# A change to a kernel

A Trainium2 kernel in Tile for eight cores. Each change is traced through the code before it is run; then its result is given, and at the end why.

## The inputs

From the reference program:

~~~python
kernel_name = 'mk_conv_preact_d1_conv_nchw64_01a86f'
~~~

The reference program's inputs, by name, type and shape, before any split over the cores:

~~~text
x: bfloat16 [2048, 64, 16, 16]
L0_conv_w_up: bfloat16 [64, 64, 4, 4]
L0_conv_b_up: bfloat16 [64]
L0_conv_w_left: bfloat16 [64, 64, 4, 4]
L0_conv_b_left: bfloat16 [64]
L0_conv_w_right: bfloat16 [64, 64, 4, 4]
L0_conv_b_right: bfloat16 [64]
~~~

## The kernel

This version passes the check below.

~~~python
import numpy as np
import concourse.bass as bass
from concourse import mybir
from concourse.libnrt import PhysicalAddress, logical_to_physical_core_id, get_dma_mask_from_physical
F32 = mybir.dt.float32
BF16 = mybir.dt.bfloat16
ACT = mybir.ActivationFunctionType
OP = mybir.AluOpType
ET = mybir.EngineType
N_ARMS = 128
ROUNDS = [2, 3, 3, 4, 5, 6, 6] + [8] * 14
OWN = 8
SMALL = 7
SLOTS = 4
STREAMS = 3
PF = 5
XBUFS = 7
WARM = {1: 3, 2: 8, 3: 5, 4: 5, 5: 5}
EARLY = (1, 2, 3, 4, 5)
PER = sum(ROUNDS)
PER0 = sum(ROUNDS[:OWN])
assert 7 * PER + PER0 == 1024
TAPS = {
    "up": [(0, 0), (0, 1), (1, 1), (2, 1), (2, 2)],
    "left": [(1, 1), (2, 0), (2, 1), (2, 2), (3, 1)],
    "right": [(1, 1), (2, 1), (2, 2), (2, 3), (3, 3)],
}
CONVS = ["up", "left", "right"]
ORDER = (1, 0, 2)
ORG = {"up": (0, 0), "left": (1, 0), "right": (1, 1)}
def out_mask():
    m = np.ones((16, 16), np.uint8)
    for i in range(9):
        m[i, 7 + i : 16] = 0
    for i in range(7):
        m[9 + i, 0 : i + 1] = 0
    m[0, 4:7] = 0
    m[1, 6:8] = 0
    for i, j in [(2, 8), (3, 9), (6, 12), (7, 13), (8, 14), (9, 14), (10, 14), (11, 15)]:
        m[i, j] = 0
    m[13:, 14:] = 0
    m[15, 13] = 0
    m[15, 7:9] = 0
    for i, j in [(13, 5), (14, 6), (8, 0), (9, 1), (7, 0), (3, 0)]:
        m[i, j] = 0
    m[0:3, 0:2] = 0
    m[0, 2] = 0
    return m
WRAPS = [
    (108, 120, [(13, -11, 2), (37, 37, 4)]),
    (139, 127, [(74, 74, 2)]),
    (23, 239, [(234, -198, 2), (20, 20, 4)]),
    (21, 249, [(247, -209, 2), (17, 17, 4)]),
    (82, 298, [(176, -256, 2)]),
    (73, 301, [(194, -262, 2)]),
]
def input_shard_spec():
    return {}
def view(ap, off, dims):
    return bass.AP(ap.tensor, ap.offset + off, [ap.ap[0], *dims])
class Arm:
    def __init__(self, arm):
        self.rank = arm.logical % 8
        base = arm.logical - self.rank
        phys = [logical_to_physical_core_id(base + q, arm.node_id_4) for q in range(8)]
        masks = [get_dma_mask_from_physical(phys[q], phys[0]) for q in range(8)]
        root = PhysicalAddress.from_phys(phys[0], node_id=arm.node_id_4)
        self.to_root = dict(pid=root.pnc, routing_id=root.rid, dma_engine_mask=masks[self.rank])
        self.incs = [bin(m).count("1") for m in masks]
def kernel(tc, ins, outs):
    nc = tc.nc
    x, out = ins["x"], outs[0]
    xv = x[:, :, :, :].rearrange("(j b) c h w -> (b c) j (h w)", b=2)
    ov = out[:, :, :, :].rearrange("(j b) c h w -> (b c) j (h w)", b=2)
    import ml_dtypes
    eye = nc.inline_tensor(np.eye(128, dtype=ml_dtypes.bfloat16), name="eye")
    mask = np.stack([out_mask()[ORG[n][0] :: 2, ORG[n][1] :: 2].flatten() for n in CONVS])
    mask = nc.inline_tensor(np.broadcast_to(mask[None], (128, 3, 64)).copy(), name="mask")
    R = len(ROUNDS)
    offs = [sum(ROUNDS[:k]) for k in range(R)]
    owns = [p if k < OWN else 0 for k, p in enumerate(ROUNDS)]
    def at(r, k, n=1):
        o = 7 * offs[k] + sum(owns[:k]) + (owns[k] + (r - 1) * ROUNDS[k] if r else 0)
        return slice(o, o + n * ROUNDS[k])
    with (
        tc.sbuf_pool(name="const", bufs=1) as cp,
        tc.sbuf_pool(name="xp", bufs=1) as xp,
        tc.sbuf_pool(name="recv", bufs=SLOTS) as rp,
        tc.sbuf_pool(name="small", bufs=4) as sp,
        tc.psum_pool(name="ps", bufs=2) as pp,
        tc.psum_pool(name="pst", bufs=1) as pt,
    ):
        scratch = rp.tile([128, 7 * 2048], BF16, name="recv")
        wsb = scratch[0:64, : 3 * 2048].rearrange("o (v f) -> o v f", v=3)
        bsb = cp.tile([128, 3, 2, 64], BF16, name="bsb")
        eyesb = cp.tile([128, 128], BF16, name="eyesb")
        msb = cp.tile([128, 3, 64], mybir.dt.uint8, name="msb")
        wl = cp.tile([128, 3, 5, 128], BF16, name="wl")
        ones = cp.tile([128, 512], BF16, name="ones")
        zeros = cp.tile([128, 512], BF16, name="zeros")
        warm = cp.tile([1, 1], F32, name="warm")
        eps = cp.tile([128, 1], F32, name="eps")
        ys = [cp.tile([128, 8, 18, 18], BF16, name=f"y{i}") for i in range(3)]
        xbuf = [xp.tile([128, 8, 256], BF16, name=f"xt{i}") for i in range(XBUFS)]
        xts = [cp.tile([128, P, 256], BF16, name=f"xs{k}") for k, P in enumerate(ROUNDS[:SMALL])]
        xts += [xbuf[i % XBUFS] for i in range(R - SMALL)]
        def load_w(eng, v):
            wd = ins["L0_conv_w_" + CONVS[v]][:, :, :, :].rearrange("o c h w -> o (c h w)")
            eng.dma_start(
                out=wsb[:, v].rearrange("o (b f) -> o b f", b=2),
                in_=bass.AP(wd.tensor, wd.offset, [wd.ap[0], [0, 2], wd.ap[1]]),
            )
        with tc.manual_schedule(engines={ET.SP}):
            for arm in tc.SwitchCoreId([ET.SP], n=N_ARMS):
                nc.sync.dma_start(out=xts[0][:], in_=xv[:, at(arm.logical % 8, 0)])
            nc.sync.dma_start(out=eyesb[:], in_=eye[:])
            load_w(nc.sync, 1)
            load_w(nc.sync, 0)
            load_w(nc.sync, 2)
            for arm in tc.SwitchCoreId([ET.SP], n=N_ARMS):
                for k in range(1, PF):
                    nc.sync.dma_start(out=xts[k][:], in_=xv[:, at(arm.logical % 8, k)])
        nc.gpsimd.dma_start(out=msb[:], in_=mask[:])
        for y, j in [(ys[1], 0), (ys[2], 0), (ys[0], 2)]:
            nc.gpsimd.memset(view(y[:], j * 324, [[324, 8 - j], [17 * 18, 2], [1, 18]]), 0.0)
            nc.gpsimd.memset(view(y[:], j * 324, [[324, 8 - j], [18, 18], [17, 2]]), 0.0)
        def prepare():
            nc.vector.memset(bsb[:], 0.0)
            for v, n in enumerate(CONVS):
                bd = ins["L0_conv_b_" + n][:]
                nc.scalar.dma_start(out=bsb[0:1, v], in_=bass.AP(bd.tensor, bd.offset, [[0, 1], [0, 2], bd.ap[0]]))
            nc.vector.memset(zeros[:], 0.0)
            nc.vector.memset(ones[:], 1.0)
            nc.vector.memset(warm[:], 1.0)
            nc.vector.memset(eps[:], 1e-5)
            nc.scalar.activation(out=warm[:], in_=warm[:], func=ACT.Sqrt)
            nc.vector.memset(view(ys[0][:], 0, [[324, 2], [17 * 18, 2], [1, 18]]), 0.0)
            nc.vector.memset(wl[0:64, :, :, 64:128], 0.0)
            nc.vector.memset(view(ys[0][:], 0, [[324, 2], [18, 18], [17, 2]]), 0.0)
            nc.vector.memset(wl[64:128, :, :, 0:64], 0.0)
        def warmup(n):
            for _ in range(n):
                nc.tensor.matmul(heat[:], zeros[:, :128], zeros[:], start=True, stop=True)
        def weights(v):
            wps = pp.tile([128, 5, 64], BF16, name="wps", tag=f"cv{v}")
            for t, (a, b) in enumerate(TAPS[CONVS[v]]):
                src = view(wsb, v * 2048 + a * 4 + b, [[16, 128]])
                nc.tensor.transpose(wps[:, t], src, eyesb[0:64, 0:64])
            for p in (0, 64):
                half = (slice(p, p + 64), v, slice(None), slice(p, p + 64))
                if v:
                    nc.scalar.copy(wl[half], wps[p : p + 64])
                else:
                    nc.vector.tensor_copy(wl[half], wps[p : p + 64])
        def stats(k):
            P, xt = ROUNDS[k], xts[k]
            st = sp.tile([128, 8, 2, 6], F32, name="st")
            return st, [lambda j=j: nc.vector.bn_stats(out=st[:, j, 0], in_=xt[:, j]) for j in range(P)]
        def moments(k, st):
            P = ROUNDS[k]
            mv = sp.tile([128, 8, 2], F32, name="mv")
            sd = sp.tile([128, 8], F32, name="sd")
            rstd = sp.tile([128, 8], F32, name="rstd")
            nmr = sp.tile([128, 8], F32, name="nmr")
            mean, var = mv[:, :P, 0], mv[:, :P, 1]
            sd, rstd, nmr = sd[:, :P], rstd[:, :P], nmr[:, :P]
            stt = nc.vector.scalar_tensor_tensor
            swap = [i ^ 1 for i in range(32)]
            before = [
                lambda: nc.vector.stream_shuffle(out=st[:, :P, 1], in_=st[:, :P, 0], mask=swap),
                *(lambda j=j: nc.vector.bn_aggr(out=mv[:, j], in_=st[:, j]) for j in range(P)),
            ]
            sqrt = lambda: nc.scalar.activation(out=sd, in_=var, func=ACT.Sqrt, bias=eps[:])
            after = [
                lambda: nc.vector.reciprocal(rstd, sd),
                lambda: stt(out=nmr, in0=mean, scalar=-1.0, in1=rstd, op0=OP.mult, op1=OP.mult),
            ]
            return (rstd, nmr), before, sqrt, after
        def weave(one, two):
            for i in range(max(len(one), len(two))):
                for steps in (one, two):
                    if i < len(steps):
                        steps[i]()
        def normalize(k, rstd, nmr):
            P, xt, y = ROUNDS[k], xts[k], ys[k % 3]
            def one(j):
                y_j = y[:, j, 1:17, 1:17]
                x_j = xt[:, j].rearrange("p (h w) -> p h w", h=16)
                a, b = rstd[:, j : j + 1], nmr[:, j : j + 1]
                if k == 0 or (k, j) == (1, 0):
                    nc.vector.tensor_scalar(out=y_j, in0=x_j, scalar1=a, scalar2=b, op0=OP.mult, op1=OP.add)
                else:
                    nc.scalar.activation(out=y_j, in_=x_j, func=ACT.Identity, bias=b, scale=a)
            return [lambda j=j: one(j) for j in range(P)]
        def wraps(k):
            P, y = ROUNDS[k], ys[k % 3]
            for i, (d, s, dims) in enumerate(WRAPS):
                copy = nc.vector.tensor_copy if k < 2 and i % 2 else nc.scalar.copy
                copy(
                    view(y[:], d, [[324, P], *([a, n] for a, _, n in dims)]),
                    view(y[:], s, [[324, P], *([b, n] for _, b, n in dims)]),
                )
        def starts(k):
            P, xt = ROUNDS[k], xts[k]
            pss = []
            for v, n in enumerate(CONVS):
                ps = pp.tile([128, 8, 8, 8], F32, name="cps", tag=f"cv{v}")
                pss.append(ps)
                r0, c0 = ORG[n]
                xo = view(xt[:], r0 * 16 + c0, [[256, P], [32, 8], [2, 8]])
                nc.tensor.matmul(ps[:, :P], eyesb[:], xo, start=True, stop=False)
                nc.tensor.matmul(
                    ps[:, :P], bsb[:, v].rearrange("a b o -> a (b o)"), ones[:, : P * 64], start=False, stop=False
                )
            return pss
        def taps(k, pss):
            P, y = ROUNDS[k], ys[k % 3]
            for v in ORDER:
                for t, (a, b) in enumerate(TAPS[CONVS[v]]):
                    rhs = view(y[:], a * 18 + b, [[324, P], [36, 8], [2, 8]])
                    nc.tensor.matmul(pss[v][:, :P], wl[:, v, t], rhs, start=False, stop=t == 4)
        def adds(k, pss):
            P, xt = ROUNDS[k], xts[k]
            steps = []
            for v in ORDER:
                r0, c0 = ORG[CONVS[v]]
                xo = view(xt[:], r0 * 16 + c0, [[256, P], [32, 8], [2, 8]])
                m = view(msb[:], v * 64, [[0, P], [8, 8], [1, 8]])
                steps.append(lambda xo=xo, m=m, ps=pss[v]: nc.vector.copy_predicated(xo, m, ps[:, :P]))
            return steps
        def exchange(k):
            P, xt, f = ROUNDS[k], xts[k], k + PF
            recv = rp.tile([128, 7 * 2048], BF16, name="recv")
            with tc.collective(
                replica_groups=[list(range(8))],
                shared_outs=[recv[:]],
                sems=2,
                alternate_barrier_sems=True,
                stream=f"s{k % STREAMS}",
            ) as cc:
                for arm in tc.SwitchCoreId([ET.Pool, ET.SP], n=N_ARMS):
                    me = Arm(arm)
                    r = me.rank
                    if r:
                        send = cc.remote_dma(
                            recv[:, (r - 1) * P * 256 : r * P * 256],
                            xt[:, :P].rearrange("p j f -> p (j f)"),
                            remote_sem=cc.sems[r // 4],
                            **me.to_root,
                        )
                        if f < R:
                            with tc.issue_after(send.ins):
                                nc.gpsimd.dma_start(out=xts[f][:, : ROUNDS[f]], in_=xv[:, at(r, f)])
                    else:
                        if OWN <= f < SMALL + XBUFS:
                            nc.gpsimd.memset(xts[f][:], 0.0)
                        cc.wait_entry_barrier(synchronizes=[recv[:]])
                        if k < OWN:
                            nc.sync.dma_start(out=ov[:, at(0, k)], in_=xt[:, :P])
                        if k == 0:
                            for g in range(PF, OWN):
                                nc.sync.dma_start(out=xts[g][:], in_=xv[:, at(0, g)])
                        for sem, q, n in [(cc.sems[0], 1, 3), (cc.sems[1], 4, 4)]:
                            src = recv[:, (q - 1) * P * 256 : (q - 1 + n) * P * 256]
                            cc.wait_inc(sem, sum(me.incs[q : q + n]), acquire=[src])
                            nc.sync.dma_start(
                                out=ov[:, at(q, k, n)], in_=src.rearrange("p (j f) -> p j f", f=256)
                            )
        heat = pt.tile([128, 512], F32, name="heat")
        with tc.manual_schedule(engines={ET.PE, ET.DVE, ET.Activation}):
            prepare()
            warmup(8)
            st = {k: stats(k) for k in range(R)}
            mo = {}
            def bn(k):
                return st[k][1] if k < R else []
            def before(k):
                mo[k] = moments(k, st[k][0])
                return mo[k][1]
            weave(bn(0), [])
            weave(before(0), [])
            mo[0][2]()
            weights(1)
            weave(mo[0][3], [])
            warmup(1)
            weave(normalize(0, *mo[0][0]), [])
            wraps(0)
            weights(0)
            pss = starts(0)
            warmup(1)
            weights(2)
            taps(0, pss)
            weave(bn(1), [])
            weave(before(1), adds(0, pss))
            mo[1][2]()
            weave(bn(2)[:1], [])
            weave(mo[1][3], [])
            pss = starts(1)
            warmup(10)
            exchange(0)
            add = []
            for k in range(R):
                norm = normalize(k + 1, *mo[k + 1][0]) if k + 1 < R else []
                if k + 2 < R:
                    next_bn = bn(k + 3)
                    steps = before(k + 2)
                    _, _, sqrt, after = mo[k + 2]
                    if k == 0:
                        weave(norm, [])
                        weave(bn(2)[1:], [])
                        weave(steps, next_bn[:1])
                        wraps(k + 1)
                        sqrt()
                        weave(next_bn[1:3], [])
                        weave(after, next_bn[3:])
                    elif k in EARLY:
                        weave(steps, add)
                        weave(norm, [])
                        wraps(k + 1)
                        sqrt()
                        weave(next_bn[:1], [])
                        weave(after, next_bn[1:])
                    else:
                        n = len(next_bn) // 2
                        weave(steps, next_bn[:n])
                        weave(norm[:3], [])
                        sqrt()
                        weave(norm[3:], [])
                        wraps(k + 1)
                        weave(next_bn[n : n + 1], [])
                        weave(after, [])
                        weave(add, next_bn[n + 1 :])
                else:
                    weave(norm, [])
                    if norm:
                        wraps(k + 1)
                    weave(add, [])
                if k:
                    exchange(k)
                if k + 1 < R:
                    if k:
                        pss = starts(k + 1)
                    taps(k + 1, pss)
                    add = adds(k + 1, pss)
                warmup(WARM.get(k + 1, 0))
~~~

## The check

Each version is built for the chip and then run in the instruction-level simulator with its race detector on. The run must end, and the outputs must be finite and agree with the reference within bounds. A version can fail by a data race, a semaphore race, a deadlock, NaN or inf, wrong values, a read of memory that it has not written, or a refusal by the build. The simulator fills memory that was never written with NaN and refuses most reads of bytes that still belong to an earlier tile. Tile gives a tile its slot at its first write; tiles of one tag take their slots in the order in which the code first writes them, while other ready work may be reordered; a deadlock over slots is found when the kernel is built.

## Change 1, to the kernel above

~~~diff
--- before.py
+++ after.py
@@ -91,7 +91,7 @@
         tc.psum_pool(name="pst", bufs=1) as pt,
     ):
         scratch = rp.tile([128, 7 * 2048], BF16, name="recv")
-        wsb = scratch[0:64, : 3 * 2048].rearrange("o (v f) -> o v f", v=3)
+        wsb = scratch[0:64, : 3 * 1024].rearrange("o (v f) -> o v f", v=3)
         bsb = cp.tile([128, 3, 2, 64], BF16, name="bsb")
         eyesb = cp.tile([128, 128], BF16, name="eyesb")
         msb = cp.tile([128, 3, 64], mybir.dt.uint8, name="msb")
@@ -106,10 +106,7 @@
         xts += [xbuf[i % XBUFS] for i in range(R - SMALL)]
         def load_w(eng, v):
             wd = ins["L0_conv_w_" + CONVS[v]][:, :, :, :].rearrange("o c h w -> o (c h w)")
-            eng.dma_start(
-                out=wsb[:, v].rearrange("o (b f) -> o b f", b=2),
-                in_=bass.AP(wd.tensor, wd.offset, [wd.ap[0], [0, 2], wd.ap[1]]),
-            )
+            eng.dma_start(out=wsb[:, v], in_=wd)
         with tc.manual_schedule(engines={ET.SP}):
             for arm in tc.SwitchCoreId([ET.SP], n=N_ARMS):
                 nc.sync.dma_start(out=xts[0][:], in_=xv[:, at(arm.logical % 8, 0)])
@@ -120,15 +117,16 @@
             for arm in tc.SwitchCoreId([ET.SP], n=N_ARMS):
                 for k in range(1, PF):
                     nc.sync.dma_start(out=xts[k][:], in_=xv[:, at(arm.logical % 8, k)])
+        with tc.manual_schedule(engines={ET.Pool}):
+            nc.gpsimd.memset(bsb[:], 0.0)
+            for v, n in enumerate(CONVS):
+                bd = ins["L0_conv_b_" + n][:]
+                nc.gpsimd.dma_start(out=bsb[0:1, v], in_=bass.AP(bd.tensor, bd.offset, [[0, 1], [0, 2], bd.ap[0]]))
         nc.gpsimd.dma_start(out=msb[:], in_=mask[:])
         for y, j in [(ys[1], 0), (ys[2], 0), (ys[0], 2)]:
             nc.gpsimd.memset(view(y[:], j * 324, [[324, 8 - j], [17 * 18, 2], [1, 18]]), 0.0)
             nc.gpsimd.memset(view(y[:], j * 324, [[324, 8 - j], [18, 18], [17, 2]]), 0.0)
         def prepare():
-            nc.vector.memset(bsb[:], 0.0)
-            for v, n in enumerate(CONVS):
-                bd = ins["L0_conv_b_" + n][:]
-                nc.scalar.dma_start(out=bsb[0:1, v], in_=bass.AP(bd.tensor, bd.offset, [[0, 1], [0, 2], bd.ap[0]]))
             nc.vector.memset(zeros[:], 0.0)
             nc.vector.memset(ones[:], 1.0)
             nc.vector.memset(warm[:], 1.0)
@@ -144,8 +142,9 @@
         def weights(v):
             wps = pp.tile([128, 5, 64], BF16, name="wps", tag=f"cv{v}")
             for t, (a, b) in enumerate(TAPS[CONVS[v]]):
-                src = view(wsb, v * 2048 + a * 4 + b, [[16, 128]])
-                nc.tensor.transpose(wps[:, t], src, eyesb[0:64, 0:64])
+                src = view(wsb, v * 1024 + a * 4 + b, [[16, 64]])
+                for p in (0, 64):
+                    nc.tensor.transpose(wps[p : p + 64, t], src, eyesb[0:64, 0:64])
             for p in (0, 64):
                 half = (slice(p, p + 64), v, slice(None), slice(p, p + 64))
                 if v:
@@ -209,16 +208,20 @@
                 r0, c0 = ORG[n]
                 xo = view(xt[:], r0 * 16 + c0, [[256, P], [32, 8], [2, 8]])
                 nc.tensor.matmul(ps[:, :P], eyesb[:], xo, start=True, stop=False)
-                nc.tensor.matmul(
-                    ps[:, :P], bsb[:, v].rearrange("a b o -> a (b o)"), ones[:, : P * 64], start=False, stop=False
-                )
+                if k:
+                    bias(k, v, ps, False)
             return pss
+        def bias(k, v, ps, stop):
+            rows = ones[:, : ROUNDS[k] * 64]
+            nc.tensor.matmul(ps[:, : ROUNDS[k]], bsb[:, v].rearrange("a b o -> a (b o)"), rows, start=False, stop=stop)
         def taps(k, pss):
             P, y = ROUNDS[k], ys[k % 3]
             for v in ORDER:
                 for t, (a, b) in enumerate(TAPS[CONVS[v]]):
                     rhs = view(y[:], a * 18 + b, [[324, P], [36, 8], [2, 8]])
-                    nc.tensor.matmul(pss[v][:, :P], wl[:, v, t], rhs, start=False, stop=t == 4)
+                    nc.tensor.matmul(pss[v][:, :P], wl[:, v, t], rhs, start=False, stop=k > 0 and t == 4)
+                if k == 0:
+                    bias(k, v, pss[v], True)
         def adds(k, pss):
             P, xt = ROUNDS[k], xts[k]
             steps = []
~~~

### Trace

1. Hunks, in order.
   - `wsb` shrinks from 3*2048 to 3*1024 columns of `scratch` (tag `recv`).
   - `load_w` becomes one plain DMA of `wd` into `wsb[:, v]`, with no doubling.
   - The `bsb` memset and the three bias DMAs move from DVE and the ACT queue in `prepare` to Pool, under `manual_schedule(engines={ET.Pool})`.
   - `weights` uses a v stride of 1024, 64 columns per source, and two transposes per tap, into `wps[0:64, t]` and `wps[64:128, t]`.
   - `starts` issues the bias matmul only for k > 0. A new function `bias(k, v, ps, stop)` issues it, and for k = 0 `taps` calls it last with `stop=True`. The tap stop flag becomes `k > 0 and t == 4`.

2. Weight load. `wd` is o by (c h w). The old transpose stepped 16 over 128 columns in 2048, which is two copies of 1024, so c = 64 with 16 values each. The new `wsb[:, v]` is [64, 1024] and so is `wd`. All 64 rows and columns 0..3071 are written by v = 1, 0, 2 on SP. No reader touches columns past 3071. Both sides are bf16, since the old HWDGE load of the same tensor had no cast and the Trainium skill ties casting DMAs to GpSimd. Shapes and dtypes agree.

3. Transpose source. `view(wsb, v * 1024 + a * 4 + b, [[16, 64]])` has, for v = 0 and tap (0,0), offset 0 and last element 63*16 = 1008. For v = 2 and tap (3,1) (were it that conv; "right" reaches (3,3) = 15), the offset is 2048 + 15 = 2063 and the last element 2063 + 1008 = 3071, the final written column. For v = 1 and tap (2,0) the span is 1024 + 8 = 1032 to 2040, within the second block. `view` keeps `wsb`'s partition step and its 64 partitions. Every byte read was written by that v's DMA, and Tile orders the read after it.

4. Transpose output. The input is [64 o, 64 c] and the identity `eyesb[0:64, 0:64]`, so the output is [64 c, 64 o]. `wps[p : p + 64, t]` is [64, 64]. Could p = 64 be illegal for the array? Input partitions start at 0, which is row position 0; output starts at 64, which is column position 64. A start at 64 is permitted for column tiling, and 64 columns from 64 fit in 128. Output dtype is bf16 like the input. Legal operands.

5. Bf16 transposes write slots in pairs as 4-byte words. Each output is a unit-step run of 64 (even) starting at byte 128*t within `wps`, so every pair is an aligned word. A transpose clears has_written bits of its bank in the quadrants it writes, but overwrites without accumulating; the p = 64 one never alters data in partitions 0..63. Taps t = 0..4 take bytes 0..639 of one 2 KiB bank. All ten transposes land apart.

6. Does `wl` get the same contents? Formerly partitions 64..127 of `wps` held c of the second copy; now they hold the same c from the second transpose. The copies `wl[half] <- wps[p : p + 64]` are unchanged, and they write the diagonal blocks, with the off-diagonal zeros from DVE in `prepare`. Equal values.

7. Can ACT copy `wps[0:64]` while PE still writes `wps[64:128, 4]`, a bank conflict? The copy p = 0 depends on its own half's last transpose, and the p = 64 transpose of t = 4 comes after that on PE. Tile serialises same-bank pairs of two engines within a tensor, so the copy waits. Even without that, they are different quadrants, which the Trainium skill reports as clean. The two halves' transposes share a row position, so the row-tile conflict does not arise either. No collision.

8. Bias on Pool. `nc.gpsimd.memset(bsb[:], 0.0)` covers 128 x 384 bf16; then the three DMAs write `bsb[0:1, v]`, [1, 2, 64] from `[[0, 1], [0, 2], bd.ap[0]]`. Does a DMA beat the memset over row 0? The accesses overlap, so Tile gives the DMA a wait on the memset. Queue order is not what is relied on. SWDGE accepts a plain copy and SBUF targets. The data waits of the removed DVE memset and ACT DMAs were only about `bsb`; `prepare`'s other memsets touch `zeros`, `ones`, `warm`, `eps`, `ys`, `wl`. Every PE reader of `bsb` still follows the DMAs in trace order, since the Pool block precedes `prepare` and all matmuls.

9. Pool neighbours: after the DMAs come the `msb` load and the `ys` memsets, none of which wait on PE, DVE or ACT. The first `exchange(0)` comes later. Nothing in the new block waits on a later instruction, so no cycle opens.

10. Accumulation, k = 0. Per v: `starts(0)` issues the identity matmul with `start=True, stop=False`; `taps(0)` adds five with stop False (`0 > 0` is False); `bias(0, v, pss[v], True)` closes. Shapes: `ps[:, :2]` is 128 columns, `ones[:, :128]` 128 rows; `bsb[:, v]` flattens to 128. `ones` is written by DVE in `prepare`. Seven matmuls, the bias once.

11. k = 1: `starts(1)` runs identity and `bias(1, v, ps, False)`; taps stop at t == 4. k = 20 is the same with P = 8, 512 columns, one bank. k = 0 therefore does not double the bias and no round loses it. `bias` is defined after `starts` but before any call, so the name resolves.

12. Does anything clear k = 0's bits between `starts(0)` and the bias? Between them PE runs `warmup(1)` into `heat` and `weights(2)`. The cv2 writes come in order: `cps` of `starts(0)` takes one slot, `wps` of `weights(2)` the other. Each tile is its own bank: 2*3 + 1 = 7 of 8. So the transposes' clears fall in another bank. `adds(0)` reads `pss[v]` and is traced after `taps(0, pss)`, so it waits for the bias too.

13. Slots: order of first writes under cv0, cv1, cv2 is unchanged, as is that of `recv` (scratch first). The scratch tile is still read last by `weights(2)`, so `recv` reuse waits as before its reads end. fp32 order of one addition changes only rounding.

14. Weighing: no step left a fault. The riskiest new access is the transpose into `wps[64:128, t]`, closed by `wps[p : p + 64, t]` starting at partition 64 with a 64x64 block and aligned pairs. Next is Pool's bias load, closed by the overlap of memset and DMA on `bsb`. The forecast is that this version passes.

Verdict before the run: it passes the check (chance of passing: 88 in 100).

### Result

The version passed the check.

## Why change 1 passed

A near version was refused by the build:

~~~text
AssertionError: matmul: the stationary operand (lhsT) lowers to [[14336, 64], [0, 2], [16, 64]], which must be a [K, M] pattern with exactly one free dimension (got 3 dims including the partition dim); slice or rearrange lhsT so its free dims merge (the compiler back end: "RHS AP can only have one free dimension")
~~~

From that version to this one:

~~~diff
--- before.py
+++ after.py
@@ -143,6 +143,7 @@
             wps = pp.tile([128, 5, 64], BF16, name="wps", tag=f"cv{v}")
             for t, (a, b) in enumerate(TAPS[CONVS[v]]):
-                src = view(wsb, v * 1024 + a * 4 + b, [[0, 2], [16, 64]])
-                nc.tensor.transpose(wps[:, t], src, eyesb[0:64, 0:64])
+                src = view(wsb, v * 1024 + a * 4 + b, [[16, 64]])
+                for p in (0, 64):
+                    nc.tensor.transpose(wps[p : p + 64, t], src, eyesb[0:64, 0:64])
             for p in (0, 64):
                 half = (slice(p, p + 64), v, slice(None), slice(p, p + 64))
~~~

The change halves the weight load, so each weight now sits in `wsb` once and both halves of `wps` must be filled from 64 source columns. That is where it could most easily have broken.

The near version kept one transpose per tap and repeated the columns with a zero step: `view(wsb, v * 1024 + a * 4 + b, [[0, 2], [16, 64]])`. The source is the stationary operand of the transpose. The build refused it: lhsT lowers to `[[14336, 64], [0, 2], [16, 64]]`, and a stationary operand must have exactly one free dimension. This rule comes from the message. A step of 0 over 2 and a step of 16 over 64 cannot merge into one dimension.

The passing version's `[[16, 64]]` has one free dimension, and the repetition moves to the output through `for p in (0, 64):` and `wps[p : p + 64, t]`. Output partition 64 is a legal column-tile start by the TensorE skill page.

The other risk is the bias. For k = 0 it is added once, by `bias(k, v, pss[v], True)` in `taps`, and for k > 0 once in `starts`. `bsb` is zeroed and loaded on Pool, traced before every matmul that reads it.

The trace in hindsight. Steps 3 and 4 decided it: one free step of 16 over 64 columns, and an output start at 64. They check bounds and tile position without stating the one-free-dimension rule that the near version broke.

Step 3 names the wrong tap at "For v = 2 and tap (3,1) (were it that conv", as its own bracket half admits: tap (3,1) belongs to "left", v = 1, and would add 13, not 15. Its bound, 2063 + 1008 = 3071 for "right" (3,3), is right.

Step 13 holds: `weights(1)`, `weights(0)`, `weights(2)` is the printed order, so `weights(2)` reads the scratch tile last.

The pass settles for the simulator the doubts on the second transposes and Pool's bias load; the chip was not run.

To carry over. When data that was stored twice for a transpose is stored once, check that the stationary operand still lowers to exactly one free dimension, and that any second output half starts at a legal column-tile partition.
